# A change to a kernel

A Trainium2 kernel in raw Bass. Each change is traced through the code before it is run; then its result is given, and at the end why.

## The inputs

From the reference program:

~~~python
kernel_name = 'mk_recurrent_d1_jaxref_r4_987214'
_drawn_inputs = setup_inputs
def setup_inputs(seed: int=0):
    np.random.seed(seed)
    _w = jnp.asarray
    def _L0_attn_setup():
        import jax, jax.numpy as jnp
        import numpy as np
        import math
        FACTOR = 1
        key = jax.random.key(seed)
        x = jax.random.normal(key, (8, 128, 1024), dtype=jnp.float32)
        return {'x': x}
    _L0_attn_in = _L0_attn_setup()
    def _L0_ffn_setup():
        import jax, jax.numpy as jnp
        import numpy as np
        LORA_SCALING = 1.0 / 2.0
        def _qlora_linear(x, wq, A, B):
            w = jnp.tile(wq, (1, 4))
            base = x @ w.T
            lora = x @ A.T @ B.T
            return base + lora * LORA_SCALING
        key = jax.random.key(seed)
        ks = jax.random.split(key, 10)
        d, h, r = (1024, 2752, 2)
        return {'x': jax.random.normal(ks[0], (16, 1, d), dtype=jnp.float32), 'w1q': jax.random.normal(ks[1], (h, d // 4), dtype=jnp.float32) * 0.02, 'a1': jax.random.normal(ks[2], (r, d), dtype=jnp.float32) * 0.02, 'b1': jax.random.normal(ks[3], (h, r), dtype=jnp.float32) * 0.02, 'w3q': jax.random.normal(ks[4], (h, d // 4), dtype=jnp.float32) * 0.02, 'a3': jax.random.normal(ks[5], (r, d), dtype=jnp.float32) * 0.02, 'b3': jax.random.normal(ks[6], (h, r), dtype=jnp.float32) * 0.02, 'w2q': jax.random.normal(ks[7], (d, h // 4), dtype=jnp.float32) * 0.02, 'a2': jax.random.normal(ks[8], (r, h), dtype=jnp.float32) * 0.02, 'b2': jax.random.normal(ks[9], (d, r), dtype=jnp.float32) * 0.02}
    _L0_ffn_in = _L0_ffn_setup()
    _d = {'L0_attn_x': _L0_attn_in['x'], 'L0_ffn_w1q': _L0_ffn_in['w1q'], 'L0_ffn_a1': _L0_ffn_in['a1'], 'L0_ffn_b1': _L0_ffn_in['b1'], 'L0_ffn_w3q': _L0_ffn_in['w3q'], 'L0_ffn_a3': _L0_ffn_in['a3'], 'L0_ffn_b3': _L0_ffn_in['b3'], 'L0_ffn_w2q': _L0_ffn_in['w2q'], 'L0_ffn_a2': _L0_ffn_in['a2'], 'L0_ffn_b2': _L0_ffn_in['b2']}
    _x0 = _d['L0_attn_x']
    _d['L0_attn_x'] = jax.random.normal(jax.random.fold_in(jax.random.key(seed), 1), (2, 2048, 1024), dtype=_x0.dtype)
    del _x0
    return _d
def setup_inputs(seed=0):
    import zlib
    import numpy as np
    out = dict(_drawn_inputs(seed))
    spreads = {}
    factors = {'L0_ffn_a1': 8.0,
     'L0_ffn_b1': 8.0,
     'L0_ffn_a3': 8.0,
     'L0_ffn_b3': 8.0,
     'L0_ffn_a2': 8.0,
     'L0_ffn_b2': 8.0}
    for name, (base, spread) in spreads.items():
        noise = np.random.default_rng([zlib.crc32(name.encode()), seed]).standard_normal(out[name].shape)
        drawn = base * np.exp(spread * noise) if base else spread * noise
        out[name] = jnp.asarray(drawn.astype(out[name].dtype))
    for name, factor in factors.items():
        out[name] = (out[name] * factor).astype(out[name].dtype)
    return out
~~~

## The kernel

This version passes the check below. Parts that the changes do not touch are left out, as marked.

~~~python
import numpy as np
from contextlib import ExitStack
import concourse.bass as bass
from concourse import mybir
F32, F32R, F16 = mybir.dt.float32, mybir.dt.float32r, mybir.dt.float16
BF16, I32, U32 = mybir.dt.bfloat16, mybir.dt.int32, mybir.dt.uint32
ACT = mybir.ActivationFunctionType
ALU = mybir.AluOpType
AX_X = mybir.AxisListType.X
RMAX = bass.bass_isa.ReduceOp.max
RADD = bass.bass_isa.ReduceOp.add
P = 128
L = 1024
TOK = 4096
G = 512
NG = TOK // G
NQ = G // P
HID = 2752
HQ = HID // 4
HN = HQ // P
TAIL = HQ - HN * P
NP_ = 4 * HN + 2
W2 = 2 * TAIL
DQ = L // 4
EPS = 1e-5
TOPK = 6
NSLOT = NP_ + 4 + 4
NUSE = 15
USE_T, USE_XFT, USE_XA = 4, 12, 14
N_CONST = 7
T_AT = (6, 11, 16, 21)
STATS_AT = (0, 7, 12, 17)
NORM_AT = (1, 8, 13, 18)
INV_AT = (1, 3, 5, 7)
def pair_rows(p):
    return P if p < 4 * HN else W2
def pair_col(p):
    return p * P if p < 4 * HN else 4 * HN * P + (p - 4 * HN) * W2
# ... lines 39 to 59 left out
    mid = np.zeros((P, 256))
    mid[127] = table(np.cos, np.array([256]), ev)[0]
# ... lines 62 to 67 left out
    low = np.zeros((P, 4), np.float32)
# ... lines 69 to 74 left out
    return dict(fwd_h=fh, fwd_l=fl, mid=mid.astype(np.float16), inv_h=ih, inv_l=il, low=low,
                ident=np.eye(P, dtype=np.float32))
def build(nc, d):
    x_d = d["x"].rearrange("(n p) c -> n p c", p=P)
    out_d = d["out"].rearrange("(n p) c -> n p c", p=P)
    with ExitStack() as ctx:
        place = [1152]
        def sb(name, shape, dt, at=None):
            size = int(np.prod(shape[1:])) * (2 if dt in (F16, BF16) else 4)
            offset = place[0] if at is None else at
            if at is None:
                place[0] += (size + 31) // 32 * 32
            return nc.alloc_sbuf_tensor_at(name, shape, dt, offset=offset)
        def sem(name):
            return ctx.enter_context(nc.semaphore(name))
# ... lines 90 to 93 left out
        bst = sb("bst", [P, 6, 2, P], F32R)
        a2st = sb("a2st", [P, NP_, 12], F32R)
        ast = sb("ast", [P, 8, P], BF16)
        fwd_h = sb("fwd_h", [P, 8, 256], F16)
        fwd_l = sb("fwd_l", [P, 8, 256], F16)
        mid = sb("mid", [P, 256], F16)
        inv_h = sb("inv_h", [P, 4, 256], F16)
        inv_l = sb("inv_l", [P, 4, 256], F16)
        ident = sb("ident", [P, P], F32)
        low = sb("low", [P, 4], F32)
        xf = sb("xf", [P, L], F32)
        xn = sb("xn", [P, L], F32)
        mir = sb("mir", [P, L], F32)
        xq = sb("xq", [P, NQ, DQ], F32)
# ... lines 108 to 111 left out
        z_at = place[0]
        zst = [sb(f"zst{q}", [P, G], F32R) for q in range(4)]
        z_hi = sb("z_hi", [P, G], F32R)
        qt_at = place[0]
        qt_h = sb("qt_h", [P, 4, G], F16)
        qt_l = sb("qt_l", [P, 4, G], F16)
        hf_at = place[0]
        hf_h = sb("hf_h", [P, HN + 1, G], F32R)
        hf_l = sb("hf_l", [P, HN + 1, G], F32R)
        hh = sb("hh", [P, 2, G], F32R)
        hl = sb("hl", [P, 2, G], F32R)
        work_at = place[0]
        h_at = work_at
# ... lines 125 to 140 left out
        bscl = sb("bscl", [P, 2], F32)
        bn = sb("bn", [P, 12], F32)
# ... lines 143 to 145 left out
        rs = sb("rs", [P, 4], F32)
        nm = sb("nm", [P, 4], F32)
# ... lines 148 to 173 left out
        xqf = xq[:].rearrange("p q c -> p (q c)")
        raw_w = [sb("raw_w1", [P, 2, HID], F32, at=hf_at), sb("raw_w3", [P, 2, HID], F32, at=work_at)]
        raw_w2 = sb("raw_w2", [P, HN + 1, L], F32, at=hf_at)
        raw_b = sb("raw_b", [P, 6, 2, P], F32, at=z_at)
        b_hi = sb("b_hi", [P, 6, 2, P], F32R, at=qt_at)
        raw_a2 = sb("raw_a2", [P, NP_, 2], F32, at=qt_at + 6144)
        a2_h = sb("a2_h", [P, NP_, 2], F32R, at=qt_at + 6144 + 192)
        a2_l = sb("a2_l", [P, NP_, 2], F32R, at=qt_at + 6144 + 384)
        a_bf = sb("a_bf", [P, 3, 32], BF16, at=qt_at + 6144 + 576)
        a_r = sb("a_r", [P, 2, 32], F32, at=qt_at + 6144 + 768)
        zh2 = sb("zh2", [12, G], F32R, at=h_at + 4 * 2 * G)
        rot = [sb("rot0", [P, L], F32, at=qt_at), sb("rot1", [P, L], F32, at=qt_at + 4 * L)]
        agg = sb("agg", [P, L], F32, at=h_at)
        def psum(name, shape, dt=F32):
            return ctx.enter_context(nc.psum_tensor(name, shape, dt))
# ... lines 189 to 191 left out
        mb = [psum(f"m{i}", [P, 512]) for i in range(3)]
        c_loaded = sem("c_loaded")
        w_loaded = [sem("w1_loaded"), sem("w3_loaded")]
        w2_loaded, x_loaded = sem("w2_loaded"), sem("x_loaded")
        a_loaded, stored = sem("a_loaded"), sem("stored")
        xr_loaded = [sem("xr0_loaded"), sem("xr1_loaded")]
        wmax_done, wall_done, wscl_done = sem("wmax_done"), sem("wall_done"), sem("wscl_done")
        wh_done, wl_done = sem("wh_done"), sem("wl_done")
        w2h_done, w2l_done = sem("w2h_done"), sem("w2l_done")
        a2h_done, b_hi_done, b_sc_done = sem("a2h_done"), sem("b_hi_done"), sem("b_sc_done")
        small_done, zeroed = sem("small_done"), sem("zeroed")
        stats_done, dev_done, normed, mirrored = sem("stats_done"), sem("dev_done"), sem("normed"), sem("mirrored")
        folded, m_ready, m_hi, m_free = sem("folded"), sem("m_ready"), sem("m_hi"), sem("m_free")
        inv_read, z_done = sem("inv_read"), sem("z_done")
        g_ready, u_ready, sil_done, mult_done = sem("g_ready"), sem("u_ready"), sem("sil_done"), sem("mult_done")
        hh_done, hl_done, z2_done, acc_done = sem("hh_done"), sem("hl_done"), sem("z2_done"), sem("acc_done")
        hfh_done, hfl_done = sem("hfh_done"), sem("hfl_done")
        zh2_done, z2_read = sem("zh2_done"), sem("z2_read")
        dn_read, s_done, final_done = sem("dn_read"), sem("s_done"), sem("final_done")
# ... lines 211 to 214 left out
        def at_slot(i, s):
            return i * NSLOT + s + 5
        def at_use(i, k):
            return i * NUSE + k + 13
        def at_free(i, k):
            return i * 11 + k + 9
        def at_high(i, k):
            return i * 11 + k + 8
        def at_pair(i, p):
            return i * NP_ + p + 1
        def at_tile(i, q, per=1, n=1):
            return i * 4 * per + q * per + n
        block = ctx.enter_context(nc.Block())
        @block.sync
        def _(sp):
            sp.dma_start(raw_w[0][:], d["w1t"]).then_inc(w_loaded[0], 16)
            sp.dma_start(xn[0:4, :], d["a13"]).then_inc(a_loaded, 16)
            sp.dma_start(xf[:], x_d[0]).then_inc(x_loaded, 16)
            sp.dma_start(ident[:], d["ident"]).then_inc(c_loaded, 16)
            sp.dma_start(low[:], d["low"]).then_inc(stored, 16)
            sp.dma_start(fwd_h[:], d["fwd_h"]).then_inc(c_loaded, 16)
            sp.dma_start(fwd_l[:], d["fwd_l"]).then_inc(c_loaded, 16)
            sp.dma_start(mid[:], d["mid"]).then_inc(c_loaded, 16)
            sp.dma_start(inv_h[:], d["inv_h"]).then_inc(c_loaded, 16)
            sp.dma_start(inv_l[:], d["inv_l"]).then_inc(c_loaded, 16)
            sp.dma_start(raw_a2[:], d["a2t"]).then_inc(c_loaded, 16)
            sp.dma_start(raw_b[:], d["b13"]).then_inc(w_loaded[1], 16)
            sp.dma_start(raw_w[1][:], d["w3t"]).then_inc(w_loaded[1], 16)
            sp.wait_ge(wl_done, 2)
            sp.dma_start(raw_w2[:], d["w2t"]).then_inc(w2_loaded, 16)
            def front_loads(i, first):
                for q in range(first, 4):
                    if q:
                        sp.wait_ge(m_ready, at_use(i, USE_T + 2 * q - 1))
                    sp.dma_start(xf[:], x_d[(i + 1) * 4 + q]).then_inc(x_loaded, 16)
            def body(i, last):
                if not last:
                    sp.wait_ge(m_ready, at_use(i - 1, USE_T + 7))
                    sp.wait_ge(stored, (i * 4 + 1) * 16)
                    front_loads(i, 0)
                    sp.wait_ge(m_ready, at_use(i, USE_T + 7))
                    sp.dma_start(xf[:], x_d[i * 4]).then_inc(xr_loaded[0], 16)
                    sp.wait_ge(m_ready, at_use(i, USE_XFT + 1))
                else:
                    sp.wait_ge(stored, (i * 4 + 1) * 16)
                    sp.dma_start(xf[:], x_d[i * 4]).then_inc(xr_loaded[0], 16)
                sp.dma_start(xqf, x_d[i * 4 + 1]).then_inc(xr_loaded[1], 16)
                for q in range(4):
                    buf = xf[:] if q % 2 == 0 else xqf
                    sp.wait_ge(final_done, at_tile(i, q))
                    sp.dma_start(out_d[i * 4 + q], buf).then_inc(stored, 16)
                    if q < 2:
                        sp.wait_ge(stored, (i * 4 + q + 2) * 16)
                        sp.dma_start(buf, x_d[i * 4 + q + 2]).then_inc(xr_loaded[q], 16)
            front_loads(-1, 1)
            with sp.Fori(0, NG - 1) as i:
                body(i, False)
            body(NG - 1, True)
            sp.wait_ge(stored, (TOK // P + 1) * 16)
        @block.gpsimd
        def _(pool):
            tt = nc.gpsimd.tensor_tensor
            def mirror(m, r):
                tt(m[:, 1:512], r[:, 1:512], r[:, 1023:512:-1], ALU.add).then_inc(mirrored, 1)
                nc.gpsimd.tensor_copy(m[:, 0:513:512], r[:, 0:513:512]).then_inc(mirrored, 1)
                tt(m[:, 513:1024], r[:, 1:512], r[:, 1023:512:-1], ALU.subtract).then_inc(mirrored, 1)
            def mirror_again(f, m):
                tt(f[:, 0:256], m[:, 0:256], m[:, 512:256:-1], ALU.add)
                tt(f[:, 256:512], m[:, 0:256], m[:, 512:256:-1], ALU.subtract)
                tt(f[:, 512:767], m[:, 513:768], m[:, 1023:768:-1], ALU.add)
                tt(f[:, 768:1023], m[:, 513:768], m[:, 1023:768:-1], ALU.subtract)
                nc.gpsimd.tensor_copy(f[:, 767:1024:256], m[:, 768:255:-512]).then_inc(folded, 1)
            def front(i, q):
                tile = (i + 1) * 4 + q
                pool.wait_ge(stats_done, tile + 1)
                tt(ve[:, q:q + 1], mv[:, q, 1:2], three[:, 0:1], ALU.add).then_inc(dev_done, 1)
                tt(nm[:, q:q + 1], mv[:, q, 0:1], three[:, 2:3], ALU.mult)
                pool.wait_ge(dev_done, 3 * tile + 1)
                tt(rs[:, q:q + 1], ve[:, q:q + 1], three[:, 1:2], ALU.pow).then_inc(dev_done, 1)
                pool.wait_ge(dev_done, 3 * tile + 2)
                tt(nm[:, q:q + 1], nm[:, q:q + 1], rs[:, q:q + 1], ALU.mult).then_inc(dev_done, 1)
                pool.wait_ge(normed, (tile + 1) * 2)
                mirror(mir, xn)
                quarters = xq[:, q, :]
                tt(quarters, xn[:, 0:256], xn[:, 256:512], ALU.add).then_inc(mirrored, 1)
                pool.wait_ge(mirrored, tile * 6 + 7)
                tt(quarters, quarters, xn[:, 512:768], ALU.add).then_inc(mirrored, 1)
                pool.wait_ge(mirrored, tile * 6 + 8)
                tt(quarters, quarters, xn[:, 768:1024], ALU.add).then_inc(mirrored, 1)
                mirror_again(xf, mir)
            def body(i, last):
                if not last:
                    front(i, 0)
                    front(i, 1)
                pool.wait_ge(rest_done, i + 1)
                tt(rest2[:], rest[:], rest[:], ALU.add)
                nc.gpsimd.drain()
                nc.gpsimd.partition_all_reduce(rest_all[:], rest2[:], P, RADD).then_inc(rall_done, 1)
                if not last:
                    front(i, 2)
                    front(i, 3)
            nc.gpsimd.memset(ast[:], 0.0).then_inc(zeroed, 1)
            for n, value in enumerate((EPS, -0.5, -1.0)):
                nc.gpsimd.memset(three[:, n:n + 1], value).then_inc(zeroed, 1)
            pool.wait_ge(zeroed, 4)
            pool.wait_ge(a_loaded, 16)
            mirror(mir[0:4, :], xn[0:4, :])
            pool.wait_ge(mirrored, 3)
            mirror_again(xqf[0:4, :], mir[0:4, :])
            for m in range(2):
                pool.wait_ge(wmax_done, m + 1)
                nc.gpsimd.partition_all_reduce(wall[:, m:m + 1], wone[:, m:m + 1], P, RMAX).then_inc(wall_done, 1)
                if m == 0:
                    pool.wait_ge(m_ready, 1)
                    front(-1, 0)
            for q in range(1, 4):
                front(-1, q)
            with pool.Fori(0, NG - 1) as i:
                body(i, False)
            body(NG - 1, True)
        @block.scalar
        def _(act):
            def A(out, in_, f=ACT.Identity, **kw):
                return nc.scalar.activation(out, in_, f, **kw)
            def normalise(i, q):
                tile = (i + 1) * 4 + q
                act.wait_ge(dev_done, 3 * tile + 3)
                for half in range(2):
                    A(xn[:, half::2], xf[:, half::2], scale=rs[:, q:q + 1], bias=nm[:, q:q + 1],
                      accum_out=xsum[:, q, half:half + 1]).then_inc(normed, 1)
            def folds_high(i, q):
                for k in range(2):
                    use = USE_T + 2 * q + k
                    act.wait_ge(m_ready, at_use(i, use))
                    A(ft_h[:, 4 * k:4 * k + 4, q * P:(q + 1) * P],
                      mb[use % 3][:].rearrange("p (k t) -> p k t", k=4), ACT.Copy).then_inc(m_hi, 1)
            def quarters_high(i):
                for k in range(2):
                    act.wait_ge(m_ready, at_use(i, USE_XFT + k))
                    A(xt_h[:, k, :], mb[(USE_XFT + k) % 3][:], ACT.Copy).then_inc(m_hi, 1)
            def z_high(i):
                act.wait_ge(m_ready, at_use(i, USE_XA))
                A(z_hi[:], mb[USE_XA % 3][:], ACT.Copy).then_inc(m_hi, 1)
            def squares(i):
                for dd in range(4):
# ... lines 360 to 384 left out
            def gate(i, p):
                n = pair_rows(p)
                act.wait_ge(g_ready, at_slot(i, p))
                if p >= 2:
                    act.wait_ge(mult_done, at_pair(i, p - 2))
                A(sil[0:n, p % 2, :], gb[p % 2][0:n, :], ACT.Silu, scale=winv[0:n, 0:1]).then_inc(sil_done, 1)
            def hidden_high(i, p):
                n = pair_rows(p)
# ... lines 393 to 396 left out
            def folded_high(i, n):
                rows = P if n < HN else W2
                act.wait_ge(acc_done, at_pair(i, min(4 * n + 3, NP_ - 1)))
                A(hf_h[0:rows, n, :], acc[0:rows, n % 2, :], ACT.Copy).then_inc(hfh_done, 1)
            def down(i):
                for q in range(4):
                    s = NP_ + q
                    buf = xf if q % 2 == 0 else xqf
                    act.wait_ge(xr_loaded[q % 2], (i * 2 + q // 2 + 1) * 16)
                    if q:
                        act.wait_ge(final_done, at_tile(i, q - 1))
                    A(xn[:], buf[:], scale=c_rs[:, q:q + 1], bias=c_nm[:, q:q + 1]).then_inc(s_done, 1)
                    act.wait_ge(g_ready, at_slot(i, s))
                    A(mir[:, 0:512], gb[s % 2][:], ACT.Silu).then_inc(dn_read, 1)
                    act.wait_ge(u_ready, at_slot(i, s))
                    A(mir[:, 512:1024], ub[s % 2][:], ACT.Silu).then_inc(dn_read, 1)
            def body(i, last):
                for p in range(NP_):
                    gate(i, p)
                    if p:
                        hidden_high(i, p - 1)
                    if p - 1 in INV_AT:
                        inverse_read(i, INV_AT.index(p - 1))
                    if p == 10:
                        act.wait_ge(dv_done, i + 1)
                        A(ex[:], dv[:, :, 0:TOPK], ACT.Exp).then_inc(ex_done, 1)
                    if not last and p in NORM_AT:
                        normalise(i, NORM_AT.index(p))
                    if not last and p - 1 in T_AT:
                        folds_high(i, T_AT.index(p - 1))
                    if p % 4 == 1 and p > 1:
                        folded_high(i, p // 4 - 1)
                hidden_high(i, NP_ - 1)
                if not last:
                    folds_high(i, 3)
                    quarters_high(i)
                folded_high(i, HN)
                act.wait_ge(z2_done, at_pair(i, NP_ - 1))
                A(zh2[:], zb[0:12, :], ACT.Copy, scale=0.5).then_inc(zh2_done, 1)
                if not last:
                    z_high(i)
                down(i)
                if not last:
                    squares(i)
            def w_high(m):
                act.wait_ge(wscl_done, m + 1)
                for k in range(2):
                    A(wt_h[m][:, k, :], raw_w[m][:, k, :], scale=wscl[:, m:m + 1]).then_inc(wh_done, 1)
            w_high(0)
            normalise(-1, 0)
            w_high(1)
            act.wait_ge(b_sc_done, 1)
            A(b_hi[:], raw_b[:], ACT.Copy).then_inc(b_hi_done, 1)
            act.wait_ge(c_loaded, 16 * N_CONST)
            A(a2_h[:], raw_a2[:], ACT.Copy).then_inc(a2h_done, 1)
            for q in range(4):
                folds_high(-1, q)
                if q < 3:
                    normalise(-1, q + 1)
            quarters_high(-1)
            z_high(-1)
            act.wait_ge(w2_loaded, 16)
            for n in range(HN + 1):
                A(w2_h[:, n, :], raw_w2[:, n, :], ACT.Copy).then_inc(w2h_done, 1)
# ... lines 461 to 466 left out
        def _(dve):
            tt, ts, stt = nc.vector.tensor_tensor, nc.vector.tensor_scalar, nc.vector.scalar_tensor_tensor
            def stats(i, q):
                tile = (i + 1) * 4 + q
                dve.wait_ge(x_loaded, (tile + 1) * 16)
                nc.vector.bn_stats(bn[:, 0:6], xf[:, 0:512])
                nc.vector.bn_stats(bn[:, 6:12], xf[:, 512:1024])
                nc.vector.drain()
                nc.vector.bn_aggr(mv[:, q, :], bn[:]).then_inc(stats_done, 1)
            def current(i):
                dve.wait_ge(normed, (i + 1) * 8)
# ... lines 478 to 486 left out
                nc.vector.drain()
                ts(c_b[:, 0, :], c_u[:], 2.0 / L, None, ALU.mult).then_inc(cur_done, 1)
            def folds_low(i, q):
                for k in range(2):
                    use = USE_T + 2 * q + k
                    dve.wait_ge(m_hi, at_high(i, use))
                    hi = ft_h[:, 4 * k:4 * k + 4, q * P:(q + 1) * P]
                    tt(ft_l[:, 4 * k:4 * k + 4, q * P:(q + 1) * P],
                       mb[use % 3][:].rearrange("p (k t) -> p k t", k=4), hi, ALU.subtract).then_inc(m_free, 1)
# ... lines 496 to 601 left out
                nc.vector.tensor_copy(xn[:], agg[:])
                nc.vector.drain()
            def final(i, q, flag):
                buf = xf if q % 2 == 0 else xqf
                dve.wait_ge(s_done, at_tile(i, q))
                nc.vector.tensor_copy(c_t[:, 0:1], xn[:, 0:1])
                nc.vector.drain()
                with dve.If(flag > 0):
                    aggregate(q)
                dve.wait_ge(dn_read, at_tile(i, q, 2, 2))
                tt(mir[:], mir[:], xn[:], ALU.mult)
                nc.vector.drain()
                tt(buf[:], buf[:], mir[:], ALU.add).then_inc(final_done, 1)
            def body(i, last):
                current(i)
                for p in range(NP_):
# ... lines 618 to 622 left out
                        add_chunk(i, p - 1)
                    if p - 2 in INV_AT:
                        top(i, INV_AT.index(p - 2))
                    if p == 9:
                        distances()
                    if p == 11:
                        weights(i)
                    if not last and p - 1 in T_AT:
                        folds_low(i, T_AT.index(p - 1))
# ... lines 632 to 651 left out
            def w_max(m):
                dve.wait_ge(w_loaded[m], 16 if m == 0 else 32)
                for k in range(2):
                    nc.vector.tensor_reduce(wmax[:, m, k:k + 1], raw_w[m][:, k, :], AX_X, ALU.max,
                                            apply_absolute_value=True)
                nc.vector.drain()
                stt(out=wone[:, m:m + 1], in0=wmax[:, m, 0:1], scalar=1e-30, in1=wmax[:, m, 1:2],
                    op0=ALU.max, op1=ALU.max).then_inc(wmax_done, 1)
            def w_scale(m):
                s = slice(m, m + 1)
                dve.wait_ge(wall_done, m + 1)
                ts(wpow[:, s], wall[:, s].bitcast(I32), 0x7F800000, None, ALU.bitwise_and)
                nc.vector.drain()
                ts(winv[:, s], wpow[:, s].bitcast(F32), 2.0 ** -14, None, ALU.mult)
                nc.vector.drain()
                nc.vector.reciprocal(wscl[:, s], winv[:, s])
                nc.vector.drain()
                ts(bscl[:, s], wscl[:, s], 0.5, None, ALU.mult).then_inc(wscl_done, 1)
            def w_low(m):
                for k in range(2):
                    dve.wait_ge(wh_done, 2 * m + k + 1)
                    stt(out=wt_l[m][:, k, :], in0=raw_w[m][:, k, :], scalar=wscl[:, m:m + 1],
                        in1=wt_h[m][:, k, :], op0=ALU.mult, op1=ALU.subtract).then_inc(wl_done, 1)
            w_max(0)
            dve.wait_ge(folded, 1)
            ts(xqf[0:4, :], xqf[0:4, :], 0.25, None, ALU.mult)
            nc.vector.drain()
            ts(xqf[0:4, 0:512:256], xqf[0:4, 0:512:256], 2.0, None, ALU.mult)
            ts(xqf[0:4, 767:1024:256], xqf[0:4, 767:1024:256], 2.0, None, ALU.mult).then_inc(small_done, 1)
            stats(-1, 0)
            w_scale(0)
            w_low(0)
            dve.wait_ge(m_ready, 1)
            m0 = mb[0][:, 0:32]
            nc.vector.tensor_copy(a_bf[:, 0, :], m0)
            nc.vector.drain()
            tt(a_r[:, 0, :], m0, a_bf[:, 0, :], ALU.subtract).then_inc(m_free, 1)
            nc.vector.drain()
            nc.vector.tensor_copy(a_bf[:, 1, :], a_r[:, 0, :])
            nc.vector.drain()
            tt(a_r[:, 1, :], a_r[:, 0, :], a_bf[:, 1, :], ALU.subtract)
            nc.vector.drain()
            nc.vector.tensor_copy(a_bf[:, 2, :], a_r[:, 1, :])
            nc.vector.drain()
            dve.wait_ge(zeroed, 1)
            for u in range(7):
                for q in range(4):
                    o = nc.vector.tensor_copy(ast[:, :, 32 * q + 4 * u:32 * q + 4 * u + 4],
                                              a_bf[:, u // 3, :].rearrange("p (k r) -> p k r", k=8))
            o.then_inc(small_done, 1)
            w_max(1)
            w_scale(1)
            nc.vector.drain()
            for m in range(2):
                o = ts(raw_b[:, :, m, :], raw_b[:, :, m, :], bscl[:, m:m + 1], None, ALU.mult)
            o.then_inc(b_sc_done, 1)
            w_low(1)
            dve.wait_ge(b_hi_done, 1)
            dve.wait_ge(stored, 16)
            dve.wait_ge(c_loaded, 16 * N_CONST)
            stt(out=bst[:], in0=b_hi[:].bitcast(F32), scalar=low[:, 1:2], in1=raw_b[:], op0=ALU.mult, op1=ALU.add)
            nc.vector.drain()
            for q in range(4):
                nc.vector.memset(zst[q][:].bitcast(F32), 0.0)
            dve.wait_ge(a2h_done, 1)
            tt(a2_l[:], raw_a2[:], a2_h[:].bitcast(F32), ALU.subtract)
            nc.vector.drain()
            for u in range(6):
                o = nc.vector.tensor_copy(a2st[:, :, 2 * u:2 * u + 2], (a2_h if u < 3 else a2_l)[:].bitcast(F32))
            o.then_inc(small_done, 1)
            for q in range(4):
                folds_low(-1, q)
                if q < 3:
                    stats(-1, q + 1)
            quarters_low(-1)
            z_stack(-1)
            for n in range(HN + 1):
# ... lines 729 to 732 left out
            stt(out=w2_h[96:P, HN, :], in0=w2_h[96:P, HN, :].bitcast(F32), scalar=low[96:P, 3:4],
                in1=raw_w2[96:P, HN, :], op0=ALU.mult, op1=ALU.add).then_inc(w2l_done, 1)
            nc.vector.drain()
            nc.vector.memset(hf_h[96:P, HN, :].bitcast(F32), 0.0)
# ... lines 737 to 743 left out
        def _(pe):
# ... lines 745 to 751 left out
            def bank_free(i, k):
                if 3 <= k < 3 + 4:
                    if not (isinstance(i, int) and i < 0):
                        pe.wait_ge(inv_read, at_tile(i, k - 3))
                    elif k == 6:
                        pe.wait_ge(m_free, at_free(i, 3))
                elif k >= 7:
                    pe.wait_ge(m_free, at_free(i, k - 3))
                else:
                    pe.wait_ge(m_free, at_free(i - 1, k + 12))
            def folds_across(i, q):
                pe.wait_ge(folded, (i + 1) * 4 + q + 2)
                for k in range(2):
                    use = USE_T + 2 * q + k
                    bank_free(i, use)
                    for j in range(4):
                        c = (4 * k + j) * P
                        o = nc.tensor.transpose(mb[use % 3][:, j * P:(j + 1) * P], xf[:, c:c + P], ident[:])
                    o.then_inc(m_ready, 1)
            def quarters_across(i):
                for k in range(2):
                    bank_free(i, USE_XFT + k)
                    for q in range(4):
                        o = nc.tensor.transpose(mb[(USE_XFT + k) % 3][:, q * P:(q + 1) * P],
                                                xq[:, q, k * P:(k + 1) * P], ident[:])
                    o.then_inc(m_ready, 1)
            def rank_in(i):
                bank_free(i, USE_XA)
                pe.wait_ge(m_free, at_free(i, USE_T + 7))
                chain(mb[USE_XA % 3][:], [(ast[:, k, :], f[:, k, :]) for k in range(8) for f in (ft_h, ft_l)])\
                    .then_inc(m_ready, 1)
            def dft(i):
                for dd in range(4):
                    s = NP_ + 4 + dd
                    c = slice(P * (dd % 2), P * (dd % 2) + P)
                    cos_k, sin_k = ((0, 1), (6, 7)) if dd < 2 else ((2, 3), (4, 5))
                    for bank, ks, ready, n in ((gb[s % 2], cos_k, g_ready, 1), (ub[s % 2], sin_k, u_ready, 2)):
                        if dd >= 2:
                            pe.wait_ge(sq_done, at_tile(i + 1, dd - 2, 2, n))
                        elif not (isinstance(i, int) and i < 0):
                            pe.wait_ge(dn_read, at_tile(i, dd + 2, 2, n))
                        terms = [t for k in ks for t in three((fwd_h[:, k, c], fwd_l[:, k, c]),
                                                              (ft_h[:, k, :], ft_l[:, k, :]))]
                        if ks == (0, 1):
                            terms += [(mid[:, c], ft_h[:, 7, :]), (mid[:, c], ft_l[:, 7, :])]
                        chain(bank[:], terms).then_inc(ready, 1)
# ... lines 798 to 829 left out
            def down(i, q):
                s, t = NP_ + q, slice(q * P, (q + 1) * P)
                banks = ((gb[s % 2], 0), (ub[s % 2], 512))
                if q < 2:
                    pe.wait_ge(sil_done, at_pair(i, NP_ - 2 + q))
                    pe.wait_ge(mult_done, at_pair(i, NP_ - 2 + q))
                else:
                    pe.wait_ge(dn_read, at_tile(i, q - 2, 2, 2))
                for n in range(HN + 1):
                    if q == 0:
                        pe.wait_ge(hfl_done, i * (HN + 1) + n + 1)
                        if n == HN:
                            pe.wait_ge(z2_read, i + 2)
                    last = n == HN
                    for bank, c in banks:
                        mm(bank[:], hf_h[:, n, t], w2_h[:, n, c:c + 512], start=n == 0, stop=False)
                    for bank, c in banks:
                        mm(bank[:], hf_h[:, n, t], w2_l[:, n, c:c + 512], start=False, stop=False)
                    for (bank, c), ready in zip(banks, (g_ready, u_ready)):
                        o = mm(bank[:], hf_l[:, n, t], w2_h[:, n, c:c + 512], start=False, stop=last)
                        if last:
                            o.then_inc(ready, 1)
            def body(i, last):
                for p in range(NP_):
                    up(i, p)
                    if p >= 2:
                        z2(i, p - 2)
                    if p in INV_AT:
                        inverse(i, INV_AT.index(p))
                    if not last and p in T_AT:
                        folds_across(i, T_AT.index(p))
                z2(i, NP_ - 2)
                if not last:
                    quarters_across(i)
                z2(i, NP_ - 1)
                if not last:
                    rank_in(i)
                for q in range(4):
                    down(i, q)
                if not last:
                    dft(i)
            pe.wait_ge(c_loaded, 16 * N_CONST)
            pe.wait_ge(small_done, 1)
            for k in range(8):
                o = nc.tensor.transpose(mb[0][:, 4 * k:4 * k + 4], xqf[0:4, k * P:(k + 1) * P], ident[0:4, 0:4])
            o.then_inc(m_ready, 1)
            for q in range(4):
                folds_across(-1, q)
            quarters_across(-1)
            pe.wait_ge(small_done, 2)
            rank_in(-1)
            dft(-1)
            pe.wait_ge(m_free, at_free(-1, USE_XA))
            pe.wait_ge(wl_done, 4)
            pe.wait_ge(small_done, 3)
            pe.wait_ge(w2l_done, 1)
            with pe.Fori(0, NG - 1) as i:
                body(i, False)
            body(NG - 1, True)
def kernel(**inputs):
# ... lines 890 to 916 left out
        a13=np.concatenate([g["a1"], g["a3"]]), b13=b13, w2t=w2t,
        a2t=np.ascontiguousarray(by_pair(g["a2"]).transpose(1, 0, 2)), **constants())
    nc = _bacc.Bacc("TRN2", target_bir_lowering=False, num_devices=1, dynamic_dma_scratch_size=1024)
    dram = {k: nc.dram_tensor(f"in_{k}", v.shape, mybir.dt.from_np(v.dtype), kind="ExternalInput").ap()
            for k, v in arrays.items()}
    dram["out"] = nc.dram_tensor("out_x", (TOK, L), F32, kind="ExternalOutput").ap()
# ... lines 923 to 926 left out
~~~

## The check

Each version is built for the chip and then run in the instruction-level simulator with its race detector on. The run must end, and the outputs must be finite and agree with the reference within bounds. A version can fail by a data race, a semaphore race, a deadlock, NaN or inf, wrong values, a read of memory that it has not written, or a refusal by the build. The simulator fills memory that was never written with NaN and refuses most reads of bytes that still belong to an earlier tile.

## Change 1, to the kernel above

~~~diff
--- before.py
+++ after.py
@@ -27,10 +27,10 @@
 NSLOT = NP_ + 4 + 4
 NUSE = 15
 USE_T, USE_XFT, USE_XA = 4, 12, 14
-N_CONST = 7
-T_AT = (6, 11, 16, 21)
-STATS_AT = (0, 7, 12, 17)
-NORM_AT = (1, 8, 13, 18)
+N_CONST = 6
+T_AT = (9, 13, 17, 21)
+STATS_AT = (0, 4, 11, 15)
+NORM_AT = (1, 6, 12, 16)
 INV_AT = (1, 3, 5, 7)
 def pair_rows(p):
     return P if p < 4 * HN else W2
@@ -101,7 +101,7 @@
         inv_l = sb("inv_l", [P, 4, 256], F16)
         ident = sb("ident", [P, P], F32)
         low = sb("low", [P, 4], F32)
-        xf = sb("xf", [P, L], F32)
+        xfs = [sb(f"xf{b}", [P, L], F32) for b in range(2)]
         xn = sb("xn", [P, L], F32)
         mir = sb("mir", [P, L], F32)
         xq = sb("xq", [P, NQ, DQ], F32)
@@ -112,12 +112,12 @@
         z_at = place[0]
         zst = [sb(f"zst{q}", [P, G], F32R) for q in range(4)]
         z_hi = sb("z_hi", [P, G], F32R)
-        qt_at = place[0]
-        qt_h = sb("qt_h", [P, 4, G], F16)
-        qt_l = sb("qt_l", [P, 4, G], F16)
         hf_at = place[0]
         hf_h = sb("hf_h", [P, HN + 1, G], F32R)
         hf_l = sb("hf_l", [P, HN + 1, G], F32R)
+        qt_h = sb("qt_h", [P, 4, G], F16, at=hf_at + 3 * 4 * G)
+        qt_l = sb("qt_l", [P, 4, G], F16, at=hf_at + (HN + 1 + 3) * 4 * G)
+        hh_at = place[0]
         hh = sb("hh", [P, 2, G], F32R)
         hl = sb("hl", [P, 2, G], F32R)
         work_at = place[0]
@@ -175,14 +175,14 @@
         raw_w = [sb("raw_w1", [P, 2, HID], F32, at=hf_at), sb("raw_w3", [P, 2, HID], F32, at=work_at)]
         raw_w2 = sb("raw_w2", [P, HN + 1, L], F32, at=hf_at)
         raw_b = sb("raw_b", [P, 6, 2, P], F32, at=z_at)
-        b_hi = sb("b_hi", [P, 6, 2, P], F32R, at=qt_at)
-        raw_a2 = sb("raw_a2", [P, NP_, 2], F32, at=qt_at + 6144)
-        a2_h = sb("a2_h", [P, NP_, 2], F32R, at=qt_at + 6144 + 192)
-        a2_l = sb("a2_l", [P, NP_, 2], F32R, at=qt_at + 6144 + 384)
-        a_bf = sb("a_bf", [P, 3, 32], BF16, at=qt_at + 6144 + 576)
-        a_r = sb("a_r", [P, 2, 32], F32, at=qt_at + 6144 + 768)
+        b_hi = sb("b_hi", [P, 6, 2, P], F32R, at=hh_at)
+        raw_a2 = sb("raw_a2", [P, NP_, 2], F32, at=hh_at + 6144)
+        a2_h = sb("a2_h", [P, NP_, 2], F32R, at=hh_at + 6144 + 192)
+        a2_l = sb("a2_l", [P, NP_, 2], F32R, at=hh_at + 6144 + 384)
+        a_bf = sb("a_bf", [P, 3, 32], BF16, at=hh_at + 6144 + 576)
+        a_r = sb("a_r", [P, 2, 32], F32, at=hh_at + 6144 + 768)
         zh2 = sb("zh2", [12, G], F32R, at=h_at + 4 * 2 * G)
-        rot = [sb("rot0", [P, L], F32, at=qt_at), sb("rot1", [P, L], F32, at=qt_at + 4 * L)]
+        rot = [sb("rot0", [P, L], F32, at=h_at + 4 * L), sb("rot1", [P, L], F32, at=h_at + 8 * L)]
         agg = sb("agg", [P, L], F32, at=h_at)
         def psum(name, shape, dt=F32):
             return ctx.enter_context(nc.psum_tensor(name, shape, dt))
@@ -192,7 +192,7 @@
         mb = [psum(f"m{i}", [P, 512]) for i in range(3)]
         c_loaded = sem("c_loaded")
         w_loaded = [sem("w1_loaded"), sem("w3_loaded")]
-        w2_loaded, x_loaded = sem("w2_loaded"), sem("x_loaded")
+        w2_loaded, x_loaded = sem("w2_loaded"), [sem("x0_loaded"), sem("x1_loaded")]
         a_loaded, stored = sem("a_loaded"), sem("stored")
         xr_loaded = [sem("xr0_loaded"), sem("xr1_loaded")]
         wmax_done, wall_done, wscl_done = sem("wmax_done"), sem("wall_done"), sem("wscl_done")
@@ -201,6 +201,7 @@
         a2h_done, b_hi_done, b_sc_done = sem("a2h_done"), sem("b_hi_done"), sem("b_sc_done")
         small_done, zeroed = sem("small_done"), sem("zeroed")
         stats_done, dev_done, normed, mirrored = sem("stats_done"), sem("dev_done"), sem("normed"), sem("mirrored")
+        quartered = sem("quartered")
         folded, m_ready, m_hi, m_free = sem("folded"), sem("m_ready"), sem("m_hi"), sem("m_free")
         inv_read, z_done = sem("inv_read"), sem("z_done")
         g_ready, u_ready, sil_done, mult_done = sem("g_ready"), sem("u_ready"), sem("sil_done"), sem("mult_done")
@@ -227,46 +228,46 @@
         block = ctx.enter_context(nc.Block())
         @block.sync
         def _(sp):
+            def front_load(i, q):
+                sp.dma_start(xfs[q % 2][:], x_d[(i + 1) * 4 + q]).then_inc(x_loaded[q % 2], 16)
+            def again_load(i, q):
+                sp.dma_start(xfs[q % 2][:], x_d[i * 4 + q]).then_inc(xr_loaded[q % 2], 16)
+            def body(i, last):
+                sp.wait_ge(m_ready, at_use(i - 1, USE_T + 7))
+                sp.wait_ge(stored, (i * 4 + 1) * 16)
+                if not last:
+                    front_load(i, 0)
+                    front_load(i, 1)
+                    for q in range(2):
+                        sp.wait_ge(m_ready, at_use(i, USE_T + 2 * q + 1))
+                        front_load(i, q + 2)
+                for q in range(2):
+                    if not last:
+                        sp.wait_ge(m_ready, at_use(i, USE_T + 2 * q + 5))
+                    again_load(i, q)
+                for q in range(4):
+                    sp.wait_ge(final_done, at_tile(i, q))
+                    sp.dma_start(out_d[i * 4 + q], xfs[q % 2][:]).then_inc(stored, 16)
+                    if q < 2:
+                        sp.wait_ge(stored, (i * 4 + q + 2) * 16)
+                        again_load(i, q + 2)
+            front_load(-1, 0)
+            sp.dma_start(xn[0:4, :], d["a13"]).then_inc(a_loaded, 16)
+            sp.dma_start(ident[:], d["ident"]).then_inc(a_loaded, 16)
+            front_load(-1, 1)
             sp.dma_start(raw_w[0][:], d["w1t"]).then_inc(w_loaded[0], 16)
-            sp.dma_start(xn[0:4, :], d["a13"]).then_inc(a_loaded, 16)
-            sp.dma_start(xf[:], x_d[0]).then_inc(x_loaded, 16)
-            sp.dma_start(ident[:], d["ident"]).then_inc(c_loaded, 16)
             sp.dma_start(low[:], d["low"]).then_inc(stored, 16)
-            sp.dma_start(fwd_h[:], d["fwd_h"]).then_inc(c_loaded, 16)
-            sp.dma_start(fwd_l[:], d["fwd_l"]).then_inc(c_loaded, 16)
-            sp.dma_start(mid[:], d["mid"]).then_inc(c_loaded, 16)
-            sp.dma_start(inv_h[:], d["inv_h"]).then_inc(c_loaded, 16)
-            sp.dma_start(inv_l[:], d["inv_l"]).then_inc(c_loaded, 16)
-            sp.dma_start(raw_a2[:], d["a2t"]).then_inc(c_loaded, 16)
             sp.dma_start(raw_b[:], d["b13"]).then_inc(w_loaded[1], 16)
             sp.dma_start(raw_w[1][:], d["w3t"]).then_inc(w_loaded[1], 16)
+            for q in range(2):
+                sp.wait_ge(m_ready, at_use(-1, USE_T + 2 * q + 1))
+                front_load(-1, q + 2)
+                if q == 0:
+                    for sbuf, name in ((raw_a2, "a2t"), (fwd_h, "fwd_h"), (fwd_l, "fwd_l"), (mid, "mid"),
+                                       (inv_h, "inv_h"), (inv_l, "inv_l")):
+                        sp.dma_start(sbuf[:], d[name]).then_inc(c_loaded, 16)
             sp.wait_ge(wl_done, 2)
             sp.dma_start(raw_w2[:], d["w2t"]).then_inc(w2_loaded, 16)
-            def front_loads(i, first):
-                for q in range(first, 4):
-                    if q:
-                        sp.wait_ge(m_ready, at_use(i, USE_T + 2 * q - 1))
-                    sp.dma_start(xf[:], x_d[(i + 1) * 4 + q]).then_inc(x_loaded, 16)
-            def body(i, last):
-                if not last:
-                    sp.wait_ge(m_ready, at_use(i - 1, USE_T + 7))
-                    sp.wait_ge(stored, (i * 4 + 1) * 16)
-                    front_loads(i, 0)
-                    sp.wait_ge(m_ready, at_use(i, USE_T + 7))
-                    sp.dma_start(xf[:], x_d[i * 4]).then_inc(xr_loaded[0], 16)
-                    sp.wait_ge(m_ready, at_use(i, USE_XFT + 1))
-                else:
-                    sp.wait_ge(stored, (i * 4 + 1) * 16)
-                    sp.dma_start(xf[:], x_d[i * 4]).then_inc(xr_loaded[0], 16)
-                sp.dma_start(xqf, x_d[i * 4 + 1]).then_inc(xr_loaded[1], 16)
-                for q in range(4):
-                    buf = xf[:] if q % 2 == 0 else xqf
-                    sp.wait_ge(final_done, at_tile(i, q))
-                    sp.dma_start(out_d[i * 4 + q], buf).then_inc(stored, 16)
-                    if q < 2:
-                        sp.wait_ge(stored, (i * 4 + q + 2) * 16)
-                        sp.dma_start(buf, x_d[i * 4 + q + 2]).then_inc(xr_loaded[q], 16)
-            front_loads(-1, 1)
             with sp.Fori(0, NG - 1) as i:
                 body(i, False)
             body(NG - 1, True)
@@ -295,40 +296,40 @@
                 tt(nm[:, q:q + 1], nm[:, q:q + 1], rs[:, q:q + 1], ALU.mult).then_inc(dev_done, 1)
                 pool.wait_ge(normed, (tile + 1) * 2)
                 mirror(mir, xn)
+                pool.wait_ge(mirrored, tile * 3 + 6)
+                mirror_again(xfs[q % 2], mir)
                 quarters = xq[:, q, :]
-                tt(quarters, xn[:, 0:256], xn[:, 256:512], ALU.add).then_inc(mirrored, 1)
-                pool.wait_ge(mirrored, tile * 6 + 7)
-                tt(quarters, quarters, xn[:, 512:768], ALU.add).then_inc(mirrored, 1)
-                pool.wait_ge(mirrored, tile * 6 + 8)
-                tt(quarters, quarters, xn[:, 768:1024], ALU.add).then_inc(mirrored, 1)
-                mirror_again(xf, mir)
+                tt(quarters, xn[:, 0:256], xn[:, 256:512], ALU.add).then_inc(quartered, 1)
+                pool.wait_ge(quartered, tile * 3 + 1)
+                tt(quarters, quarters, xn[:, 512:768], ALU.add).then_inc(quartered, 1)
+                pool.wait_ge(quartered, tile * 3 + 2)
+                tt(quarters, quarters, xn[:, 768:1024], ALU.add).then_inc(quartered, 1)
             def body(i, last):
                 if not last:
-                    front(i, 0)
-                    front(i, 1)
+                    for q in range(4):
+                        front(i, q)
                 pool.wait_ge(rest_done, i + 1)
                 tt(rest2[:], rest[:], rest[:], ALU.add)
                 nc.gpsimd.drain()
                 nc.gpsimd.partition_all_reduce(rest_all[:], rest2[:], P, RADD).then_inc(rall_done, 1)
-                if not last:
-                    front(i, 2)
-                    front(i, 3)
             nc.gpsimd.memset(ast[:], 0.0).then_inc(zeroed, 1)
             for n, value in enumerate((EPS, -0.5, -1.0)):
                 nc.gpsimd.memset(three[:, n:n + 1], value).then_inc(zeroed, 1)
             pool.wait_ge(zeroed, 4)
-            pool.wait_ge(a_loaded, 16)
+            pool.wait_ge(a_loaded, 32)
             mirror(mir[0:4, :], xn[0:4, :])
             pool.wait_ge(mirrored, 3)
             mirror_again(xqf[0:4, :], mir[0:4, :])
-            for m in range(2):
+            def largest(m):
                 pool.wait_ge(wmax_done, m + 1)
                 nc.gpsimd.partition_all_reduce(wall[:, m:m + 1], wone[:, m:m + 1], P, RMAX).then_inc(wall_done, 1)
-                if m == 0:
-                    pool.wait_ge(m_ready, 1)
-                    front(-1, 0)
-            for q in range(1, 4):
-                front(-1, q)
+            pool.wait_ge(m_ready, 1)
+            front(-1, 0)
+            largest(0)
+            front(-1, 1)
+            front(-1, 2)
+            largest(1)
+            front(-1, 3)
             with pool.Fori(0, NG - 1) as i:
                 body(i, False)
             body(NG - 1, True)
@@ -340,7 +341,7 @@
                 tile = (i + 1) * 4 + q
                 act.wait_ge(dev_done, 3 * tile + 3)
                 for half in range(2):
-                    A(xn[:, half::2], xf[:, half::2], scale=rs[:, q:q + 1], bias=nm[:, q:q + 1],
+                    A(xn[:, half::2], xfs[q % 2][:, half::2], scale=rs[:, q:q + 1], bias=nm[:, q:q + 1],
                       accum_out=xsum[:, q, half:half + 1]).then_inc(normed, 1)
             def folds_high(i, q):
                 for k in range(2):
@@ -401,7 +402,7 @@
             def down(i):
                 for q in range(4):
                     s = NP_ + q
-                    buf = xf if q % 2 == 0 else xqf
+                    buf = xfs[q % 2]
                     act.wait_ge(xr_loaded[q % 2], (i * 2 + q // 2 + 1) * 16)
                     if q:
                         act.wait_ge(final_done, at_tile(i, q - 1))
@@ -417,7 +418,7 @@
                         hidden_high(i, p - 1)
                     if p - 1 in INV_AT:
                         inverse_read(i, INV_AT.index(p - 1))
-                    if p == 10:
+                    if p == 12:
                         act.wait_ge(dv_done, i + 1)
                         A(ex[:], dv[:, :, 0:TOPK], ACT.Exp).then_inc(ex_done, 1)
                     if not last and p in NORM_AT:
@@ -442,17 +443,20 @@
                 act.wait_ge(wscl_done, m + 1)
                 for k in range(2):
                     A(wt_h[m][:, k, :], raw_w[m][:, k, :], scale=wscl[:, m:m + 1]).then_inc(wh_done, 1)
+            normalise(-1, 0)
             w_high(0)
-            normalise(-1, 0)
+            normalise(-1, 1)
+            folds_high(-1, 0)
+            normalise(-1, 2)
             w_high(1)
             act.wait_ge(b_sc_done, 1)
             A(b_hi[:], raw_b[:], ACT.Copy).then_inc(b_hi_done, 1)
+            folds_high(-1, 1)
+            normalise(-1, 3)
             act.wait_ge(c_loaded, 16 * N_CONST)
             A(a2_h[:], raw_a2[:], ACT.Copy).then_inc(a2h_done, 1)
-            for q in range(4):
-                folds_high(-1, q)
-                if q < 3:
-                    normalise(-1, q + 1)
+            folds_high(-1, 2)
+            folds_high(-1, 3)
             quarters_high(-1)
             z_high(-1)
             act.wait_ge(w2_loaded, 16)
@@ -468,9 +472,9 @@
             tt, ts, stt = nc.vector.tensor_tensor, nc.vector.tensor_scalar, nc.vector.scalar_tensor_tensor
             def stats(i, q):
                 tile = (i + 1) * 4 + q
-                dve.wait_ge(x_loaded, (tile + 1) * 16)
-                nc.vector.bn_stats(bn[:, 0:6], xf[:, 0:512])
-                nc.vector.bn_stats(bn[:, 6:12], xf[:, 512:1024])
+                dve.wait_ge(x_loaded[q % 2], ((i + 1) * 2 + q // 2 + 1) * 16)
+                nc.vector.bn_stats(bn[:, 0:6], xfs[q % 2][:, 0:512])
+                nc.vector.bn_stats(bn[:, 6:12], xfs[q % 2][:, 512:1024])
                 nc.vector.drain()
                 nc.vector.bn_aggr(mv[:, q, :], bn[:]).then_inc(stats_done, 1)
             def current(i):
@@ -602,7 +606,7 @@
                 nc.vector.tensor_copy(xn[:], agg[:])
                 nc.vector.drain()
             def final(i, q, flag):
-                buf = xf if q % 2 == 0 else xqf
+                buf = xfs[q % 2]
                 dve.wait_ge(s_done, at_tile(i, q))
                 nc.vector.tensor_copy(c_t[:, 0:1], xn[:, 0:1])
                 nc.vector.drain()
@@ -623,9 +627,9 @@
                         add_chunk(i, p - 1)
                     if p - 2 in INV_AT:
                         top(i, INV_AT.index(p - 2))
-                    if p == 9:
+                    if p == 11:
                         distances()
-                    if p == 11:
+                    if p == 13:
                         weights(i)
                     if not last and p - 1 in T_AT:
                         folds_low(i, T_AT.index(p - 1))
@@ -672,15 +676,13 @@
                     dve.wait_ge(wh_done, 2 * m + k + 1)
                     stt(out=wt_l[m][:, k, :], in0=raw_w[m][:, k, :], scalar=wscl[:, m:m + 1],
                         in1=wt_h[m][:, k, :], op0=ALU.mult, op1=ALU.subtract).then_inc(wl_done, 1)
-            w_max(0)
+            stats(-1, 0)
             dve.wait_ge(folded, 1)
             ts(xqf[0:4, :], xqf[0:4, :], 0.25, None, ALU.mult)
             nc.vector.drain()
             ts(xqf[0:4, 0:512:256], xqf[0:4, 0:512:256], 2.0, None, ALU.mult)
             ts(xqf[0:4, 767:1024:256], xqf[0:4, 767:1024:256], 2.0, None, ALU.mult).then_inc(small_done, 1)
-            stats(-1, 0)
-            w_scale(0)
-            w_low(0)
+            stats(-1, 1)
             dve.wait_ge(m_ready, 1)
             m0 = mb[0][:, 0:32]
             nc.vector.tensor_copy(a_bf[:, 0, :], m0)
@@ -693,36 +695,40 @@
             nc.vector.drain()
             nc.vector.tensor_copy(a_bf[:, 2, :], a_r[:, 1, :])
             nc.vector.drain()
+            w_max(0)
+            w_scale(0)
+            w_low(0)
+            folds_low(-1, 0)
+            w_max(1)
+            stats(-1, 2)
+            w_scale(1)
+            nc.vector.drain()
+            for m in range(2):
+                o = ts(raw_b[:, :, m, :], raw_b[:, :, m, :], bscl[:, m:m + 1], None, ALU.mult)
+            o.then_inc(b_sc_done, 1)
+            w_low(1)
+            folds_low(-1, 1)
+            stats(-1, 3)
+            dve.wait_ge(b_hi_done, 1)
+            dve.wait_ge(stored, 16)
+            stt(out=bst[:], in0=b_hi[:].bitcast(F32), scalar=low[:, 1:2], in1=raw_b[:], op0=ALU.mult, op1=ALU.add)
+            nc.vector.drain()
+            for q in range(4):
+                nc.vector.memset(zst[q][:].bitcast(F32), 0.0)
             dve.wait_ge(zeroed, 1)
             for u in range(7):
                 for q in range(4):
                     o = nc.vector.tensor_copy(ast[:, :, 32 * q + 4 * u:32 * q + 4 * u + 4],
                                               a_bf[:, u // 3, :].rearrange("p (k r) -> p k r", k=8))
             o.then_inc(small_done, 1)
-            w_max(1)
-            w_scale(1)
-            nc.vector.drain()
-            for m in range(2):
-                o = ts(raw_b[:, :, m, :], raw_b[:, :, m, :], bscl[:, m:m + 1], None, ALU.mult)
-            o.then_inc(b_sc_done, 1)
-            w_low(1)
-            dve.wait_ge(b_hi_done, 1)
-            dve.wait_ge(stored, 16)
-            dve.wait_ge(c_loaded, 16 * N_CONST)
-            stt(out=bst[:], in0=b_hi[:].bitcast(F32), scalar=low[:, 1:2], in1=raw_b[:], op0=ALU.mult, op1=ALU.add)
-            nc.vector.drain()
-            for q in range(4):
-                nc.vector.memset(zst[q][:].bitcast(F32), 0.0)
             dve.wait_ge(a2h_done, 1)
             tt(a2_l[:], raw_a2[:], a2_h[:].bitcast(F32), ALU.subtract)
             nc.vector.drain()
             for u in range(6):
                 o = nc.vector.tensor_copy(a2st[:, :, 2 * u:2 * u + 2], (a2_h if u < 3 else a2_l)[:].bitcast(F32))
             o.then_inc(small_done, 1)
-            for q in range(4):
-                folds_low(-1, q)
-                if q < 3:
-                    stats(-1, q + 1)
+            folds_low(-1, 2)
+            folds_low(-1, 3)
             quarters_low(-1)
             z_stack(-1)
             for n in range(HN + 1):
@@ -766,9 +772,10 @@
                     bank_free(i, use)
                     for j in range(4):
                         c = (4 * k + j) * P
-                        o = nc.tensor.transpose(mb[use % 3][:, j * P:(j + 1) * P], xf[:, c:c + P], ident[:])
+                        o = nc.tensor.transpose(mb[use % 3][:, j * P:(j + 1) * P], xfs[q % 2][:, c:c + P], ident[:])
                     o.then_inc(m_ready, 1)
             def quarters_across(i):
+                pe.wait_ge(quartered, (i + 2) * 12)
                 for k in range(2):
                     bank_free(i, USE_XFT + k)
                     for q in range(4):
@@ -868,7 +875,7 @@
                     down(i, q)
                 if not last:
                     dft(i)
-            pe.wait_ge(c_loaded, 16 * N_CONST)
+            pe.wait_ge(a_loaded, 32)
             pe.wait_ge(small_done, 1)
             for k in range(8):
                 o = nc.tensor.transpose(mb[0][:, 4 * k:4 * k + 4], xqf[0:4, k * P:(k + 1) * P], ident[0:4, 0:4])
@@ -878,6 +885,7 @@
             quarters_across(-1)
             pe.wait_ge(small_done, 2)
             rank_in(-1)
+            pe.wait_ge(c_loaded, 16 * N_CONST)
             dft(-1)
             pe.wait_ge(m_free, at_free(-1, USE_XA))
             pe.wait_ge(wl_done, 4)
~~~

### Trace

1. The hunks in order:
 - Constants: `N_CONST` 7→6; `T_AT`, `STATS_AT`, `NORM_AT` move.
 - SBUF: `xf` becomes `xfs[0..1]`. `qt_h`/`qt_l` move into `hf_h`/`hf_l`. `b_hi`, `raw_a2`, `a2_h`, `a2_l`, `a_bf`, `a_r` move over `hh`/`hl`. `rot` moves into the work area.
 - Semaphores: `x_loaded` becomes two, `quartered` is new.
 - sync: the tile loads are rewritten and odd tiles leave `xqf`.
 - gpsimd: `mirror_again` comes before the quarters, four fronts come before `rest_done`, and the prologue is reordered.
 - scalar: `xfs`, exp at p=12, prologue order.
 - vector: `xfs`, `distances` at 11, `weights` at 13, prologue order.
 - tensor: `xfs[q % 2]`, a `quartered` wait, `c_loaded` waited later.

2. Sizes. HN=5, NP_=22, TAIL=48, W2=96. `hf_h` and `hf_l` take 12288 bytes each. `raw_w1` takes 22016 and `raw_w2` 24576, and both end at or before `hh_at`. `hh`+`hl` take 8192 bytes. The guests there end at 6144+768+256=7168, so they do not reach `raw_w[1]` at `work_at`. Net space falls by 4096 bytes (-8192, +4096).

3. `qt_h` sits at hf_at+6144 for 4096 bytes: slots 3 and 4 of `hf_h`. `qt_l` takes slots 3 and 4 of `hf_l`. Could `folded_high` overwrite it before the inverse reads it? Slot n=3 is written at ACT p=17, and inverses are issued at p=1,3,5,7 with their reads at ACT p=2,4,6,8. Could the next spectrum overwrite live hf? The `dft` follows all four `down` calls on TensorE, whose matmuls complete in program order by the Trainium skill's TensorE page, and its results are announced by `g_ready`/`u_ready`. The tail memset touches slot 5 only. The exact writers of `qt` and the prologue's order against `raw_w2` lie in left-out lines (`squares`, `spectrum`, the end of the vector prologue).

4. `rot` now lies at h_at+4096 and +8192, and `zh2` is at h_at+4096 too. `zh2` is written before `down`; VectorE's `z2_stack` reads it and a drain follows, so it is consumed before any `final`. Which other work buffers lie under `rot` is left out. `aggregate` runs only under `flag > 0`. For these random inputs, lag 0 should dominate the softmax overwhelmingly, so that branch is expected not to run.

5. Guests over `hh`. `a_bf` is last read by the `ast` copies and `b_hi` by `bst`, both on VectorE before `small_done` 3. TensorE waits for 3 before body 0, so `hidden_high(0,0)` follows. `raw_b` in `zst` is read by the `stt` into `bst`, a drain follows, then the memsets. These are ordered.

6. Constant loads: six names are issued, 6×16=96, and all waits are for 96. `ident` moved to `a_loaded`, where both waiters ask 32 = `a13`+`ident`. The vector wait on `c_loaded` vanished. Who orders `raw_a2` there? `dve.wait_ge(a2h_done, 1)`, which ACT gives after its own `c_loaded` wait. `fwd_h` is first used in `dft(-1)`, after the moved wait; `inv_h` is used later.

7. `x_loaded` counts: tile q of front i waits ((i+1)*2+q//2+1)*16. Prologue: q=0,1 wait for 16, q=2,3 for 32. i=0: 48,48,64,64. Each buffer's next load waits for `m_ready` of both transposes of the former tile, so no two loads share a semaphore in flight. `xr_loaded` likewise gets (i,0) then (i,2), with `stored` between. `again_load(i,0)` waits for use 9, the end of tile 2; `again_load(i,1)` waits for use 11. Body start waits for stored (4i+1)*16: `low` plus all earlier outputs. The last body reloads after that.

8. `mirrored`: 3 from the a13 mirror, then 3 per tile. The wait `tile*3+6` is 6 for tile 0, 9 for tile 1, 99 for tile 31. `quartered`: 3 per tile; waits 1 and 2 precede the dependent adds. `(i + 2) * 12` is 12 for i=-1, 24 for i=0, 96 for i=6 = 32 tiles.

9. `folded` now fires before the quarters read `xn`. Could `down` overwrite `xn` under the last quarters? ACT passes `quarters_high`, hence TensorE's `quarters_across`, which waits for `quartered`. Could the next `normalise` overwrite it? It needs dev_done 3*tile+3, which Pool issues after those adds and after waiting on its own intermediate results. The skill's GPSIMD page warns about different cores; here each core handles the same partitions in every such op, and the semaphore requires all cores.

10. `xq` reuse: front(0,0) needs stats(0,0), placed after `quarters_low(-1)` on VectorE, which needs the transposes. Later groups wait through `stored`, behind `down`. In the prologue, `pool.wait_ge(m_ready, 1)` guards `xqf[0:4]`, `xn[0:4]` and the small transposes.

11. Prologue progress, followed by hand. stats 0, folded 1, small_done 1, stats 1, m_ready 1, m_free 1. Pool front 0 pairs with normalise 0, then largest 0 after w_max 0, w_high 0, w_low 0. Front 1 and normalise 1; folds 0 (uses 4,5 → m_ready 3, m_free 3). Tile 2 loads; w_max 1, stats 2, front 2, normalise 2, largest 1, w_scale 1, w_high 1, b_sc, b_hi, w_low 1, folds 1 (use 6 needs m_free 1, use 7 needs 2). Tile 3 loads at m_ready 5; stats 3, front 3, normalise 3, a2_h, then folds 2 and 3, whose banks need m_free 3,4,5,6. No cycle appears.

12. Body progress. Inverses use indices 0..3 at p≤7 and folds start at 9, so `m_ready` order equals use order. stats 2 at p=11 needs tile 2, loaded after TensorE p=9, which needs front 0 and inv_read 1 and 2. stats 3 at p=15 needs TensorE p=13 (use 7 needs the folds_low of p=10). Normalise at 12 and 16 follow. Exp at ACT 12 follows `distances` at vector 11 and precedes `weights` at 13. No cycle appears.

13. Could the late `rest_done` service hang? Pool reaches it after front 3, hence after stats 3 at p=15, while `weights` is at 13. A wait on `rall_done` inside `weights` would be a cycle. That wait is in left-out lines; the printed use of the result is `flag` in `final`, after all pairs. Nothing printed makes a cycle.

14. Weighing: every printed count closes. The riskiest new access is the `qt` pair living inside hf slots 3 and 4. It closes on `INV_AT` ending at 7 against `folded_high` n=3 at p=17, and on `dft` after `down`. Remaining doubt is in the unseen `spectrum` and `rall_done` lines. The forecast is a pass.

Verdict before the run: it passes the check (chance of passing: 80 in 100).

### Result

The version passed the check.

## Why change 1 passed

A near version deadlocked:

~~~text
DeadlockException: Deadlock detected!
simulate(): machine quiescent with 14 timeline(s) still parked — deadlock:
  Core 0: PL waits for DVE, DVE waits for ACT, ACT waits for PL.
  The program has branches, so an instruction said to be still to come may never run.
  Core 0: PL is stuck at I-478 (TensorTensor, kernel.py:312): rest_done (Sem157) is 0 and must be >= 1. DVE I-1736 (TensorReduce, kernel.py:539) would add 1, but comes 5 instructions after I-1727, where DVE is stuck; 1 more instruction would add to it.
[cut]
~~~

From that version to this one:

~~~diff
--- before.py
+++ after.py
@@ -307,13 +307,10 @@
             def body(i, last):
                 if not last:
-                    front(i, 0)
-                    front(i, 1)
+                    for q in range(4):
+                        front(i, q)
                 pool.wait_ge(rest_done, i + 1)
                 tt(rest2[:], rest[:], rest[:], ALU.add)
                 nc.gpsimd.drain()
                 nc.gpsimd.partition_all_reduce(rest_all[:], rest2[:], P, RADD).then_inc(rall_done, 1)
-                if not last:
-                    front(i, 2)
-                    front(i, 3)
             nc.gpsimd.memset(ast[:], 0.0).then_inc(zeroed, 1)
             for n, value in enumerate((EPS, -0.5, -1.0)):
~~~

The place most likely to break is Pool's one in-order queue, which serves both `front` and the request `pool.wait_ge(rest_done, i + 1)`. Change 1 moves `NORM_AT[2]` from 13 to 12 and `weights` from 11 to 13. ACT therefore has `normalise(i, 2)` in its queue at p=12, ahead of its gate for p=13, while `weights` stands at the vector engine's p=13. `normalise(i, 2)` starts with `act.wait_ge(dev_done, 3 * tile + 3)`, and only Pool's `front(i, 2)` supplies that count.

The near version kept `front(i, 2)` and `front(i, 3)` behind the `rest_done` wait. Its message gives the cycle: PL waits for DVE, DVE for ACT, ACT for PL. Pool was stuck with `rest_done` at 0, needing 1. DVE I-1736 would add it but comes 5 instructions after the stuck I-1727. Likely ACT sat in `normalise(0, 2)` at p=12 and DVE sat at about p=13, short of the increment; the message names neither of those waits, and `weights` is left out.

In this version `for q in range(4):` with `front(i, q)` precedes the wait, so no normalise of body i depends on that same body's `rest_done`. The kernel before the change was protected by its places: `weights` at 11, `normalise(i, 2)` at 13. The rule comes from the code and the message: a queue held at a wait cannot issue later work that the awaited engine needs.

On a chip. No chip run of this version is shown, and a pass in the simulator leaves that open.

The trace in hindsight. The forecast was right. Step 12 decided it, placing `stats`, the normalises at 12 and 16, the exp and `weights` in one order; step 13 looked at the late service of `rest_done`. Neither says that the old Pool order would now close a cycle, so the key move was checked but not singled out. Step 13's doubt is settled: no left-out wait on `rall_done` stopped this run. Steps 3 and 4 left `qt` and `rot` partly to unseen lines; the pass shows no race on `qt` in the simulator, and says something of `rot` only if the `flag > 0` branch ran. Step 4's expectation that the `flag > 0` branch does not run was a guess about the data, and the result does not confirm it.

To carry over. When pipeline places such as `NORM_AT` or the `weights` position move, retrace every in-order queue that serves two chains: work another engine needs before it can signal must not be queued behind the wait for that signal.
